# Gated cross-attention and quantised FFN block: folding the last hidden maximum into one reduction and splitting the final down-projection step by token halves

A Trainium2 kernel in raw Bass, reviewed for correctness before it was run.

## The reference

~~~python
import numpy as np
import jax
import jax.numpy as jnp
def _softmax(x, axis=-1):
    return jax.nn.softmax(x, axis=axis)
def _gelu(x):
    return jax.nn.gelu(x, approximate=True)
def _silu(x):
    return jax.nn.silu(x)
def _sigmoid(x):
    return jax.nn.sigmoid(x)
def _layernorm(x, axis=-1, eps=1e-05):
    m = jnp.mean(x, axis=axis, keepdims=True)
    v = jnp.var(x, axis=axis, keepdims=True)
    return (x - m) / jnp.sqrt(v + eps)
def _scatter_add(tgt, idx, src, axis=0):
    return tgt.at[idx].add(src)
def _segment_sum(src, seg, n):
    return jax.ops.segment_sum(src, seg, n)
kernel_name = 'mk_flamingo_gated_d1_seqx_r4_978543'
def setup_inputs(seed: int=0):
    np.random.seed(seed)
    _w = jnp.asarray
    def _rec_inputs():
        import jax
        import jax.numpy as jnp
        _rk = jax.random.key(seed)
        x = 7.22e-05 + 1 * jax.random.normal(jax.random.fold_in(_rk, 1), (8, 256, 256), jnp.float32)
        _lenS = 256 - jax.random.randint(jax.random.fold_in(_rk, 7), (8,), 0, max(1, 256 // 4) + 1, jnp.int32)
        _lenS2 = 256 - jax.random.randint(jax.random.fold_in(_rk, 8), (8,), 0, max(1, 256 // 4) + 1, jnp.int32)
        _ctx_1024P = jax.random.normal(jax.random.fold_in(_rk, 11), (8, 16, 256), jnp.float32)
        _ctx_1024c = jax.random.dirichlet(jax.random.fold_in(_rk, 511), 0.3 * jnp.ones((16,), jnp.float32), (8, 256))
        _ctx_1024t = jnp.einsum('bsk,bkd->bsd', _ctx_1024c, _ctx_1024P)
        _ctx_1024t = _ctx_1024t * jax.lax.rsqrt(jnp.mean(jnp.square(_ctx_1024t)) + 1e-12) * 0.953939
        ctx_1024 = 4.13588e-05 + 0.999923 * (_ctx_1024t + 0.3 * jax.random.normal(jax.random.fold_in(_rk, 611), (8, 256, 256), jnp.float32))
        _g = jax.random.normal(jax.random.fold_in(_rk, 9001), (2, 1), jnp.float32)
        _g = jnp.sign(_g) * jnp.maximum(jnp.abs(_g), 1.0) + (_g == 0) * 1.0
        g_xattn = _g[0]
        g_ffn = _g[1]
        return (x, ctx_1024, g_xattn, g_ffn)
    x, ctx_1024, g_xattn, g_ffn = _rec_inputs()
    def _L0_xattn_setup():
        import jax, jax.numpy as jnp
        import numpy as np
        SEQD, EMBD, HEAD = (512, 256, 256)
        BATCH = 4
        key = jax.random.key(seed)
        ks = jax.random.split(key, 6)
        q = jax.random.normal(ks[0], (BATCH, SEQD, EMBD), dtype=jnp.float32)
        k = jax.random.normal(ks[1], (BATCH, SEQD, EMBD), dtype=jnp.float32)
        v = jax.random.normal(ks[2], (BATCH, SEQD, EMBD), dtype=jnp.float32)
        s = 1.0 / np.sqrt(EMBD)
        Wq = jax.random.uniform(ks[3], (HEAD, EMBD), jnp.float32, -s, s)
        Wk = jax.random.uniform(ks[4], (HEAD, EMBD), jnp.float32, -s, s)
        Wv = jax.random.uniform(ks[5], (HEAD, EMBD), jnp.float32, -s, s)
        return {'q': q, 'k': k, 'v': v, 'Wq': Wq, 'Wk': Wk, 'Wv': Wv}
    _L0_xattn_all = _L0_xattn_setup()
    _L0_xattn_in = {k: v for k, v in _L0_xattn_all.items() if k in ('Wq', 'Wk', 'Wv')}
    del _L0_xattn_all
    def _L0_ffn_setup():
        import jax, jax.numpy as jnp
        import numpy as np
        QMAX = 127.0
        def _ste_round(v):
            return v + jax.lax.stop_gradient(jnp.round(v) - v)
        def _act_fake_quant(x, clip_factor):
            scale = jax.nn.sigmoid(clip_factor) * jnp.max(jnp.abs(x)) / QMAX
            return jnp.clip(_ste_round(x / scale), -QMAX - 1.0, QMAX) * scale
        def _weight_fake_quant(w):
            scale = jnp.max(jnp.abs(w), axis=1, keepdims=True) / QMAX
            return jnp.clip(_ste_round(w / scale), -QMAX - 1.0, QMAX) * scale
        key = jax.random.key(seed)
        k1, k2, k3, k4 = jax.random.split(key, 4)
        B, S, H, I = (8, 2048, 256, 704)
        return {'x': jax.random.normal(k1, (B, S, H), dtype=jnp.float32), 'clip_x': jnp.full((1,), 4.0, dtype=jnp.float32), 'clip_down': jnp.full((1,), 4.0, dtype=jnp.float32), 'w_gate': jax.random.normal(k2, (I, H), dtype=jnp.float32) * 0.02, 'w_up': jax.random.normal(k3, (I, H), dtype=jnp.float32) * 0.02, 'w_down': jax.random.normal(k4, (H, I), dtype=jnp.float32) * 0.02}
    _L0_ffn_all = _L0_ffn_setup()
    _L0_ffn_in = {k: v for k, v in _L0_ffn_all.items() if k in ('clip_x', 'clip_down', 'w_gate', 'w_up', 'w_down')}
    del _L0_ffn_all
    return {'x': x, 'ctx_1024': ctx_1024, 'g_xattn': g_xattn, 'g_ffn': g_ffn, 'L0_xattn_Wq': _L0_xattn_in['Wq'], 'L0_xattn_Wk': _L0_xattn_in['Wk'], 'L0_xattn_Wv': _L0_xattn_in['Wv'], 'L0_ffn_clip_x': _L0_ffn_in['clip_x'], 'L0_ffn_clip_down': _L0_ffn_in['clip_down'], 'L0_ffn_w_gate': _L0_ffn_in['w_gate'], 'L0_ffn_w_up': _L0_ffn_in['w_up'], 'L0_ffn_w_down': _L0_ffn_in['w_down']}
def reference(x, ctx_1024, g_xattn, g_ffn, L0_xattn_Wq, L0_xattn_Wk, L0_xattn_Wv, L0_ffn_clip_x, L0_ffn_clip_down, L0_ffn_w_gate, L0_ffn_w_up, L0_ffn_w_down):
    import jax
    import jax.numpy as jnp
    def _L0_xattn_ref(q, k, v, Wq, Wk, Wv):
        import jax, jax.numpy as jnp
        import numpy as np
        SEQD, EMBD, HEAD = (512, 256, 256)
        BATCH = 4
        seqd = q.shape[1]
        qh = jnp.einsum('bse,he->bsh', q, Wq)
        kh = jnp.einsum('bse,he->bsh', k, Wk)
        vh = jnp.einsum('bse,he->bsh', v, Wv)
        scores = jnp.einsum('bqh,bkh->bqk', qh, kh) / jnp.sqrt(jnp.float32(HEAD))
        causal = jnp.tril(jnp.ones((seqd, seqd), dtype=bool))
        scores = jnp.where(causal, scores, -jnp.inf)
        probs = jax.nn.softmax(scores, axis=1)
        return jnp.einsum('bqk,bkh->bqh', probs, vh)
    def _L0_ffn_ref(x, clip_x, clip_down, w_gate, w_up, w_down):
        import jax, jax.numpy as jnp
        import numpy as np
        QMAX = 127.0
        def _ste_round(v):
            return v + jax.lax.stop_gradient(jnp.round(v) - v)
        def _act_fake_quant(x, clip_factor):
            scale = jax.nn.sigmoid(clip_factor) * jnp.max(jnp.abs(x)) / QMAX
            return jnp.clip(_ste_round(x / scale), -QMAX - 1.0, QMAX) * scale
        def _weight_fake_quant(w):
            scale = jnp.max(jnp.abs(w), axis=1, keepdims=True) / QMAX
            return jnp.clip(_ste_round(w / scale), -QMAX - 1.0, QMAX) * scale
        xq = _act_fake_quant(x, clip_x[0])
        gate = jnp.einsum('bsh,ih->bsi', xq, _weight_fake_quant(w_gate))
        up = jnp.einsum('bsh,ih->bsi', xq, _weight_fake_quant(w_up))
        h = _act_fake_quant(jax.nn.silu(gate) * up, clip_down[0])
        return jnp.einsum('bsi,hi->bsh', h, _weight_fake_quant(w_down))
    x = x + jnp.tanh(g_xattn[0]) * _L0_xattn_ref(_layernorm(x, axis=-1), ctx_1024, ctx_1024, L0_xattn_Wq, L0_xattn_Wk, L0_xattn_Wv)
    x = x + jnp.tanh(g_ffn[0]) * _L0_ffn_ref(_layernorm(x, axis=-1), L0_ffn_clip_x, L0_ffn_clip_down, L0_ffn_w_gate, L0_ffn_w_up, L0_ffn_w_down)
    return x
_drawn_inputs = setup_inputs
def setup_inputs(seed=0):
    import zlib
    import numpy as np
    out = dict(_drawn_inputs(seed))
    spreads = {}
    factors = {}
    for name, (base, spread) in spreads.items():
        noise = np.random.default_rng([zlib.crc32(name.encode()), seed]).standard_normal(out[name].shape)
        drawn = base * np.exp(spread * noise) if base else spread * noise
        out[name] = jnp.asarray(drawn.astype(out[name].dtype))
    for name, factor in factors.items():
        out[name] = (out[name] * factor).astype(out[name].dtype)
    return out
~~~

## The kernel before

This version passed the check below.

Parts that the change does not touch are left out, as marked.

~~~python
from contextlib import ExitStack
import concourse.bass as bass
from concourse import mybir
P = 128
F32 = mybir.dt.float32
BF16 = mybir.dt.bfloat16
I16 = mybir.dt.int16
ALU = mybir.AluOpType
ACT = mybir.ActivationFunctionType
AX = mybir.AxisListType
B, S, D, I = 8, 256, 256, 704
KT = D // P
QT = S // P
NT = B * QT
HALF = B * S // 2
CH = 512
FULL = I // P
REST = I - FULL * P
SLOTS = FULL + 1
WD_BLOCKS = FULL + 2
STEPS = NT // 2
LAST = B - 1
HQ_BUFS = 3
WIDE_FROM = 4
QMAX = 127.0
LN_EPS = 1e-5
MASKED = -1e30
SCORE_SCALE = float(D) ** -0.5
WARM_AT_START = 10
WARM_BEFORE_MAX = 2
WARM_AT_BARRIER2 = 7
FIRST_SLOTS = 6
SECOND_ACT_SLOTS = 7
THIRD_ACT_SLOTS = 7
def gated_block(nc, x, xc_in, wq_in, wk_in, wvT_in, scalars_in, wgu_in, wd_in, spread, out):
    assert S == 256 and D == 256 and REST == P // 2 and B == 8 and HALF == 2 * CH
    with ExitStack() as stack:
        def sb(name, shape, dt=F32):
            return stack.enter_context(nc.sbuf_tensor(name, shape, dt))
        def sem(name):
            return stack.enter_context(nc.semaphore(name))
        xs = sb("xs", [P, NT, D])
        shared = sb("shared", [P, (2 * FULL + 1) * HALF])
        XC = B * 2 * KT * S
        xc = shared[:, 0:XC].rearrange("p (b n t s) -> p b n t s", b=B, n=2, t=KT)
        wgu = shared[:, XC:XC + SLOTS * 2 * D].rearrange("p (s n d) -> p s n d", s=SLOTS, n=2)
        hid = shared[:].rearrange("p (s n) -> p s n", n=HALF)
        wq_sb = sb("wq_sb", [P, KT, D])
        wk_sb = sb("wk_sb", [P, KT, D])
        wvT = sb("wvT", [P, KT, D])
        wvT_g = sb("wvT_g", [P, KT, D])
        wd = sb("wd", [P, KT, WD_BLOCKS * P])
        scalars = sb("scalars", [P, 4])
        tanh_g = sb("tanh_g", [P, 2])
        exp_clip = sb("exp_clip", [P, 2])
        one_exp = sb("one_exp", [P, 2])
        sig_clip = sb("sig_clip", [P, 2])
        clip_scale = sb("clip_scale", [P, 2])
        ident = sb("ident", [P, P])
        ident_bf = sb("ident_bf", [P, P], BF16)
        causal = sb("causal", [P, S])
        dense = nc.const_aps.tensor(1.0, (P, CH), BF16)
        ones = sb("ones", [P, P])
        minus_half = sb("minus_half", [P, QT])
        bnq = sb("bnq", [P, KT, 6])
        mvq = sb("mvq", [P, KT, 2])
        wq_c = sb("wq_c", [P, KT, D])
        a_sb = sb("a_sb", [P, KT, D])
        bn1 = sb("bn1", [P, B, QT, 6])
        bn2 = sb("bn2", [P, B, QT, 6])
        mv1 = sb("mv1", [P, B, QT, 2])
# ... lines 72 to 92 left out
        xmax_all = sb("xmax_all", [P, B - 2 + 2 * QT])
        wmax = sb("wmax", [P, SLOTS, 2])
        wscale = sb("wscale", [P, SLOTS, 2])
        winv = sb("winv", [P, SLOTS, 2])
        wgu_i16 = sb("wgu_i16", [P, 2, 2, D], I16)
        wgu_q = sb("wgu_q", [P, SLOTS, 2, D], BF16)
        wdmax = sb("wdmax", [P, KT])
        wdscale = sb("wdscale", [P, KT])
        wdinv = sb("wdinv", [P, KT])
        wd_i16 = sb("wd_i16", [P, KT, WD_BLOCKS * P], I16)
        wd_q = sb("wd_q", [P, KT, WD_BLOCKS * P], BF16)
        wguT = sb("wguT", [P, SLOTS, 2, KT, P], BF16)
        wdT = sb("wdT", [P, WD_BLOCKS, D], BF16)
        col_max = sb("col_max", [P, 2])
        clip_diag = sb("clip_diag", [P, 2, P])
        act_scale = sb("act_scale", [P, 2])
        act_inv = sb("act_inv", [P, 2])
        gu_scale = sb("gu_scale", [P, SLOTS, 2])
        ints = sb("ints", [P, HQ_BUFS * (2 * FULL + 1) * P], I16)
        xq_i16 = sb("xq_i16", [P, KT, B * S], I16)
        xq = sb("xq", [P, KT, B * S], BF16)
        silu0 = sb("silu0", [P, HALF])
        silu1 = [sb(f"silu1_{p}", [P, HALF]) for p in range(2)]
        up_sb = [sb(f"up_sb{p}", [P, HALF]) for p in range(2)]
        hmax = sb("hmax", [P, FULL + 1])
        out_scale = sb("out_scale", [P, KT])
        hq_i16 = [ints[:, p * (2 * FULL + 1) * P:(p + 1) * (2 * FULL + 1) * P].rearrange("p (s n) -> p s n", n=P)
                  for p in range(HQ_BUFS)]
        hq = [sb(f"hq{p}", [P, 2 * FULL + 1, P], BF16) for p in range(HQ_BUFS)]
        ps = stack.enter_context(nc.psum_tensor("ps", [P, 8, CH], F32))
        U, V0, V1, SC, AT, X2, RB, WT = range(8)
        VB = (V0, V1, WT, V0, V1, WT, V0, V1)
        TB = (U, V0, V1, SC, X2, WT, AT, RB)
        TURN_ORDER = (0, 1, 2, 4, 5, 3, 7, 6)
        def bank(n):
            return ps[:, n, :]
        def bank2(n):
            return ps[:, n, :].rearrange("p (t d) -> p t d", t=2)
        def inverse2(b):
            return rstd2[:, b] if b < LAST - 1 else xfactor[:, B - 2 + QT * (b - B + 2):B - 2 + QT * (b - B + 3)]
        def xn2_rows(b):
            return xn2[:, QT * b:QT * (b + 1), :]
        def turned(b):
            return TURN_ORDER.index(b) + 1
        def ctxT(b):
            return xc[:, b, 0]
        def xT(b):
            return xc[:, b, 1]
        def query_bank(b, f):
            return bank(SC)[:, 0:S] if b == 0 and f == 1 else bank2(U)[:, f, :]
        def values_bank(b, k):
            return bank2(X2 if b == LAST and k == 1 else VB[b])[:, k, :]
        x1T = xn2[:].rearrange("p t d -> p (t d)").rearrange("p (c t n) -> p c t n", c=STEPS, t=KT)
        X1T_BANKS = (4, 5, 6, 7, 0, 1, 2, 3)
        def down_half(c, t):
            if c in (0, STEPS - 1):
                return ps[:, 6 + t, 0:2 * P]
            return bank2(c - 1)[:, t, :]
# ... lines 151 to 232 left out
        hid_done = [sem(f"hid_done{h}") for h in range(2)]
        hmax_done = sem("hmax_done")
        out_scale_done = sem("out_scale_done")
        hq_int_act = sem("hq_int_act")
        hq_int_dve = sem("hq_int_dve")
        hq_int_pool = sem("hq_int_pool")
        hq_ready = sem("hq_ready")
        down_done = sem("down_done")
        res_done = sem("res_done")
        stored = sem("stored")
        X_GROUPS = ((0, 1), (1, 2), (2, 4), (4, 6), (6, 8))
# ... lines 244 to 247 left out
        def _(sp):
            def load_x(n):
                b0, b1 = X_GROUPS[n]
                sp.dma_start(xs[:, QT * b0:QT * b1, :], x[:, QT * b0:QT * b1, :]).then_inc(x_here[n], 16)
            def load_xc(b):
                sp.dma_start(xc[:, b], xc_in[b]).then_inc(xc_here[b - 2], 16)
            def load_wgu(n):
                sp.dma_start(wgu[:, 2 * n:2 * n + 2], wgu_in[:, 2 * n:2 * n + 2]).then_inc(wgu_here[n], 16)
            sp.dma_start(wq_sb[:, 0], wq_in[:, 0]).then_inc(wq_here[0], 16)
            sp.dma_start(wk_sb[:], wk_in).then_inc(wk_here, 16)
            sp.dma_start(ctxT(0), xc_in[0, :, 0]).then_inc(c_here[0], 16)
            sp.dma_start(xT(0)[:, 0], xc_in[0, :, 1, 0]).then_inc(xT0_here[0], 16)
            sp.dma_start(xT(1), xc_in[1, :, 1]).then_inc(xT1_here, 16)
            sp.dma_start(ctxT(1), xc_in[1, :, 0]).then_inc(c_here[1], 16)
            sp.wait_ge(wv_here, 16)
            load_x(2)
            load_xc(2)
# ... lines 265 to 268 left out
            load_xc(4)
            sp.dma_start(wd[:], wd_in).then_inc(wd_here, 16)
            load_xc(5)
            load_wgu(2)
            load_x(4)
            load_xc(6)
            load_xc(7)
            for b in range(WIDE_FROM, B):
                n = b - WIDE_FROM
                sp.wait_ge(rstd1_done, b + 1)
                sp.dma_start(spread[n], rstd1[:, b]).then_inc(spread_out, 16)
                sp.wait_ge(spread_out, 16 * (n + 1))
                everywhere = spread[n].rearrange("p t -> (p t)").unsqueeze(0).to_broadcast([P, P * QT])
                sp.dma_start(r_wide[:, n].rearrange("q p t -> q (p t)"), everywhere).then_inc(r_wide_here[n], 16)
            for s in range(SLOTS):
                sp.wait_ge(wgu_q_done, s + 1)
                sp.dma_start_transpose(wguT[:, s].rearrange("p n k i -> p (n k) i"),
                                       wgu_q[:, s].rearrange("p n d -> p (n d)")).then_inc(wguT_here, 16)
            sp.wait_ge(wd_q_done, 1)
            for t in range(KT):
                sp.dma_start_transpose(wdT[:, :, t * P:(t + 1) * P], wd_q[:, t]).then_inc(wdT_here, 16)
            for c in range(STEPS - 1):
                sp.wait_ge(res_done, c + 1)
                sp.dma_start(out[:, c], x1T[:, c]).then_inc(stored, 16)
            for t in range(KT):
                sp.wait_ge(res_done, STEPS + t)
                sp.dma_start(out[:, STEPS - 1, t], x1T[:, STEPS - 1, t]).then_inc(stored, 16)
            sp.wait_ge(stored, 16 * (STEPS + 1))
        @block.gpsimd
        def _(pool):
            nc.gpsimd.memset(ones[:], 1.0).then_inc(ones_set, 1)
            nc.gpsimd.memset(ident[:], 0.0).then_inc(zeroed, 1)
            nc.gpsimd.memset(causal[:], 0.0).then_inc(zeroed, 1)
            nc.gpsimd.memset(minus_half[:], -0.5).then_inc(consts, 1)
            pool.wait_ge(zeroed, 2)
            nc.gpsimd.affine_select(out=ident[:], in_=ident[:], compare_op=ALU.not_equal, fill=1.0, base=0,
                                    pattern=[[-1, P]], channel_multiplier=1).then_inc(consts, 1)
            nc.gpsimd.affine_select(out=causal[:, 0:P], in_=causal[:, 0:P], compare_op=ALU.is_ge, fill=MASKED, base=0,
                                    pattern=[[1, P]], channel_multiplier=-1).then_inc(consts, 1)
            pool.wait_ge(consts, 3)
            nc.gpsimd.tensor_copy(ident_bf[:], ident[:]).then_inc(consts, 1)
            nc.gpsimd.memset(xfactor[:], 1.0).then_inc(factors_set, 1)
            def inverse_deviation1(b):
                pool.wait_ge(mv1_done, b + 1)
                nc.gpsimd.tensor_scalar(var1[:, b], mv1[:, b, :, 1], LN_EPS, 1.0, ALU.add, ALU.mult).then_inc(
                    var1_done, 1)
                pool.wait_ge(var1_done, b + 1)
                nc.gpsimd.tensor_tensor(rstd1[:, b], var1[:, b], minus_half[:], ALU.pow).then_inc(rstd1_done, 1)
            def inverse_deviation2(b):
                pool.wait_ge(mv2_done, b + 1 if b < LAST else B + 1)
                nc.gpsimd.tensor_scalar(var2[:, b], mv2[:, b, :, 1], LN_EPS, 1.0, ALU.add, ALU.mult).then_inc(
                    var2_done, 1)
                pool.wait_ge(var2_done, b + 1)
# ... lines 322 to 324 left out
            def apply2(b):
                nc.gpsimd.tensor_scalar(neg_mean[:, b], mv2[:, b, :, 0], -1.0, 1.0, ALU.mult, ALU.mult).then_inc(
                    neg_mean_done, 1)
                pool.wait_ge(neg_mean_done, b + 1)
                pool.wait_ge(rstd2_done, b + 1)
                for t in range(QT):
                    last = nc.gpsimd.tensor_scalar(xn2[:, QT * b + t, :], xs[:, QT * b + t, :], neg_mean[:, b, t:t + 1],
                                                   rstd2[:, b, t:t + 1], ALU.add, ALU.mult)
                last.then_inc(xn2_ready, 1)
            for b in range(3):
# ... lines 335 to 337 left out
            nc.gpsimd.tensor_scalar(wvT_g[:].rearrange("p k d -> p (k d)"), wvT[:].rearrange("p k d -> p (k d)"),
                                    tanh_g[:, 0:1], 1.0, ALU.mult, ALU.mult).then_inc(wv_g_ready, 1)
            for b in range(B):
                if b == LAST - 1:
# ... lines 342 to 352 left out
            for b in (LAST - 1, LAST):
                pool.wait_ge(rstd2_done, b + 1)
                pool.wait_ge(neg_dev_done, QT * (b - LAST + 2))
                for t in range(QT):
                    last = nc.gpsimd.tensor_scalar(xn2[:, QT * b + t, :], neg_dev[:, QT * (b - LAST + 1) + t, :],
                                                   inverse2(b)[:, t:t + 1], -1.0, ALU.mult, ALU.mult)
                last.then_inc(xn2_ready, 1)
            pool.wait_ge(act_inv_done, 1)
            pool.wait_ge(xn2T_ready, 2)
            nc.gpsimd.tensor_scalar(xq_i16[:, :, 2 * CH:3 * CH], xn2T[:], act_inv[:, 0:1], 1.0, ALU.mult,
                                    ALU.mult).then_inc(xq_int_pool, 1)
            pool.wait_ge(act_scale_done, 1)
            nc.gpsimd.tensor_scalar(gu_scale[:].rearrange("p s n -> p (s n)"), wscale[:].rearrange("p s n -> p (s n)"),
                                    act_scale[:, 0:1], 1.0, ALU.mult, ALU.mult).then_inc(gu_scale_done, 1)
            for i in range(FULL):
                pool.wait_ge(silu_done[1], i + 1)
                pool.wait_ge(up_out_done, i + 1)
                nc.gpsimd.tensor_tensor(hid[:, 2 * i + 1, :], up_sb[i % 2][:], silu1[i % 2][:],
                                        ALU.mult).then_inc(hid_done[1], 1)
            pool.wait_ge(act_scale_done, 2)
            nc.gpsimd.tensor_scalar(out_scale[:], wdscale[:], act_scale[:, 1:2], tanh_g[:, 1:2], ALU.mult,
                                    ALU.mult).then_inc(out_scale_done, 1)
            pool.wait_ge(act_inv_done, 2)
            for c in (2, 3):
                pool.wait_ge(hq_ready, c - 1)
                nc.gpsimd.tensor_scalar(hq_i16[c % HQ_BUFS][:, THIRD_ACT_SLOTS:, :],
                                        hid[:, THIRD_ACT_SLOTS:, c * P:(c + 1) * P], act_inv[:, 1:2], 1.0, ALU.mult,
                                        ALU.mult).then_inc(hq_int_pool, 1)
        @block.tensor
        def _(pe):
# ... lines 383 to 427 left out
            def attend(b):
# ... lines 429 to 436 left out
                nc.tensor.matmul(bank2(AT)[:, 1, :], probs1[p][:], vh[p][:, 1, :], start=False,
                                 stop=True).then_inc(attn_done, 1)
            def transposes2(b):
                pe.wait_ge(xn2_ready, b + 1)
# ... lines 441 to 445 left out
            def spread_max(n, bk):
                pe.wait_ge(clip_diag_done, 2)
                pe.wait_ge(col_max_done, n + 1)
                nc.tensor.matmul(bank(bk)[:, 0:P], col_max[:, n:n + 1].to_broadcast([P, P]), clip_diag[:, n, :],
                                 start=True, stop=True).then_inc(max_spread, 1)
            warm_up(WARM_AT_START, AT)
            pe.wait_ge(wk_here, 16)
# ... lines 453 to 504 left out
            pe.wait_ge(vh_ready, QT * LAST + 1)
            nc.tensor.matmul(bank(RB)[:, 0:D], probs0[p][:, 0:P], vh[p][:, 0, :], start=False, stop=True).then_inc(
                attn_done, 1)
            nc.tensor.matmul(bank(SC)[:, 0:D], probs0[p][:, P:S], vh[p][:, 0, :], start=False, stop=False)
            pe.wait_ge(exp_done, B + 1)
            pe.wait_ge(vh_ready, QT * LAST + 2)
            nc.tensor.matmul(bank(SC)[:, 0:D], probs1[p][:], vh[p][:, 1, :], start=False, stop=True).then_inc(
                attn_done, 1)
            for b in (0, 1, 2, 4, 5):
# ... lines 514 to 521 left out
            transposes2(6)
            pe.wait_ge(wguT_here, 16 * SLOTS)
            def gate_banks_read(half):
                return silu_done[half]
# ... lines 526 to 532 left out
            def hidden(i, half):
                for g, (read, done) in enumerate(((gate_banks_read(half), gate_done[half]),
# ... lines 535 to 537 left out
                    for c in range(2):
                        for k in range(KT):
                            if i == 0 and g == 0:
                                gate_input(half, c, k)
                            col = (2 * half + c) * CH
                            last = nc.tensor.matmul(bank(4 * half + 2 * g + c), wguT[:, i, g, k, :],
                                                    xq[:, k, col:col + CH], start=(k == 0), stop=(k == KT - 1))
                    last.then_inc(done, 1)
# ... lines 546 to 552 left out
            for c in range(2):
                for g, done in enumerate((gate_done[0], up_done[0])):
                    for half in range(2):
                        rows = slice(half * REST, (half + 1) * REST)
                        for k in range(KT):
                            col = (2 * half + c) * CH
                            last = nc.tensor.matmul(ps[rows, 2 * g + c, :], wguT[:, FULL, g, k, rows],
                                                    xq[:, k, col:col + CH], start=(k == 0), stop=(k == KT - 1))
                    last.then_inc(done, 1)
            def turn_x1(c):
                for t in range(KT):
                    for half in range(2):
                        last = nc.tensor.transpose(bank(X1T_BANKS[c])[:, (2 * t + half) * P:(2 * t + half + 1) * P],
                                                   xs[:, STEPS * half + c, t * P:(t + 1) * P], ident[:])
                last.then_inc(x1_turned, 1)
            pe.wait_ge(silu_done[1], FULL)
# ... lines 569 to 581 left out
            keep_warm(WARM_AT_BARRIER2, 6)
            def down_products(c, t, slots):
                cols = slice(t * P, (t + 1) * P)
                for i in slots:
                    if i < FULL:
                        nc.tensor.matmul(down_half(c, t), wdT[:, i, cols],
                                         hq[c % HQ_BUFS][:, 2 * i:2 * i + 2, :].rearrange("p h n -> p (h n)"),
                                         start=(i == 0), stop=False)
                    else:
                        for half in range(2):
                            last = nc.tensor.matmul(down_half(c, t)[:, half * P:(half + 1) * P],
                                                    wdT[:, FULL + half, cols], hq[c % HQ_BUFS][:, 2 * FULL, :],
                                                    start=False, stop=(half == 1))
                        last.then_inc(down_done, 1)
            pe.wait_ge(wdT_here, 16 * KT)
            first = FIRST_SLOTS // 2
            for part, slots in enumerate((range(0, first), range(first, SLOTS))):
                pe.wait_ge(hq_ready, part + 1)
                for t in range(KT):
                    down_products(0, t, slots)
            for c in range(1, STEPS):
                pe.wait_ge(hq_ready, c + 2)
                if c < STEPS - 1:
                    pe.wait_ge(x1T_ready, min(c + 4, STEPS))
                else:
                    pe.wait_ge(res_done, 1)
                for t in range(KT):
                    down_products(c, t, range(SLOTS))
        @block.scalar
        def _(act):
            act.dma_start(wq_sb[:, 1], wq_in[:, 1]).then_inc(wq_here[1], 16)
            act.dma_start(xs[:, 0:QT, :], x[:, 0:QT, :]).then_inc(x_here[0], 16)
            act.dma_start(wvT[:], wvT_in).then_inc(wv_here, 16)
            act.dma_start(xT(0)[:, 1], xc_in[0, :, 1, 1]).then_inc(xT0_here[1], 16)
            act.dma_start(xs[:, QT:2 * QT, :], x[:, QT:2 * QT, :]).then_inc(x_here[1], 16)
            act.dma_start(scalars[:], scalars_in).then_inc(scalars_here, 16)
            def deviation_out(b):
                act.wait_ge(rb_done, b + 1)
                nc.scalar.copy(r_bc[b % 2][:], bank(RB)[:, 0:S]).then_inc(rbc_ready, 1)
            def exponentials(b):
                p = b % 2
                act.wait_ge(max_done, b + 1)
                first = nc.scalar.activation(probs0[p][:], neg_scores[p][:, 0:S], ACT.Exp, bias=neg_max[:, b, 0:1], scale=-1.0,
                                     accum_out=row_sum[:, b, 0:1])
                if b == LAST:
                    first.then_inc(exp_done, 1)
                    act.wait_ge(max_done, b + 2)
                nc.scalar.activation(probs1[p][:], neg_scores[p][:, S:S + P], ACT.Exp, bias=neg_max[:, b, 1:2],
                                     scale=-1.0, accum_out=row_sum[:, b, 1:2]).then_inc(exp_done, 1)
            def values_out(b):
                act.wait_ge(v_done, b + 1)
                act.wait_ge(inv_sum_done, b + 1)
# ... lines 634 to 653 left out
            def x1T_out(c):
                act.wait_ge(x1_turned, c + 1)
                nc.scalar.copy(x1T[:, c].rearrange("p t n -> p (t n)"), bank(X1T_BANKS[c])).then_inc(x1T_ready, 1)
            for e, bk in enumerate((X2, AT)):
                act.wait_ge(a_mm, e + 1)
# ... lines 659 to 740 left out
        def _(dve):
# ... lines 742 to 751 left out
            def scale_queries(b, f):
                dve.wait_ge(u_done, KT * b + f + 1)
                dve.wait_ge(rbc_ready, b + 1)
                nc.vector.tensor_tensor(uT[b % 2][:, f, :], query_bank(b, f), r_bc[b % 2][:],
                                        ALU.mult).then_inc(uT_ready, 1)
            def scale_queries_whole(b):
                dve.wait_ge(u_done, KT * (b + 1))
                if b < WIDE_FROM:
                    dve.wait_ge(rbc_ready, b + 1)
                    nc.vector.tensor_tensor(uT[b % 2][:], bank2(U), r_bc[b % 2][:].unsqueeze(1).to_broadcast([P, KT, S]),
                                            ALU.mult).then_inc(uT_ready, KT)
                else:
                    dve.wait_ge(r_wide_here[b - WIDE_FROM], 16)
                    r_rows = r_wide[:, b - WIDE_FROM].rearrange("q p t -> q t p")
                    nc.vector.tensor_tensor(uT[b % 2][:].rearrange("q f (t p) -> q f t p", t=QT),
                                            bank2(U).rearrange("q f (t p) -> q f t p", t=QT),
                                            r_rows.unsqueeze(1).to_broadcast([P, KT, QT, P]),
                                            ALU.mult).then_inc(uT_ready, KT)
            def row_max(b):
                dve.wait_ge(scores_done, b + 1)
# ... lines 772 to 781 left out
            def residual(b):
                dve.wait_ge(attn_done, b + 1)
                rows = xs[:, QT * b:QT * (b + 1), :].rearrange("p t d -> p (t d)")
                nc.vector.scalar_tensor_tensor(out=rows, in0=bank(AT), scalar=tanh_g[:, 0:1], in1=rows, op0=ALU.mult,
                                               op1=ALU.add).then_inc(x1_done, 1)
            def stats2(b):
                dve.wait_ge(x1_done, b + 1)
# ... lines 789 to 796 left out
            def largest2(b):
                dve.wait_ge(xn2_ready, b + 1)
                nc.vector.tensor_reduce(xmax[:, b:b + 1], xn2_rows(b).rearrange("p t d -> p (t d)"), AX.X, ALU.max,
                                        apply_absolute_value=True).then_inc(xmax_done, 1)
            def weight_max(n):
                dve.wait_ge(wgu_here[n], 16)
                nc.vector.tensor_reduce(wmax[:, 2 * n:2 * n + 2, :].rearrange("p s n -> p (s n)"),
                                        wgu[:, 2 * n:2 * n + 2].rearrange("p s n d -> p (s n) d"), AX.X, ALU.max,
                                        apply_absolute_value=True).then_inc(wmax_done, 1)
            def weight_scale(n):
                dve.wait_ge(wmax_done, n + 1)
                nc.vector.tensor_scalar(wscale[:, 2 * n:2 * n + 2], wmax[:, 2 * n:2 * n + 2], 1.0 / QMAX, None,
                                        ALU.mult).then_inc(wscale_done, 1)
                dve.wait_ge(wscale_done, n + 1)
                nc.vector.reciprocal(winv[:, 2 * n:2 * n + 2], wscale[:, 2 * n:2 * n + 2]).then_inc(winv_done, 1)
# ... lines 812 to 819 left out
            def down_weight_max(t):
                if t == 0:
                    dve.wait_ge(wd_here, 16)
                nc.vector.tensor_reduce(wdmax[:, t:t + 1], wd[:, t, 0:I], AX.X, ALU.max,
                                        apply_absolute_value=True).then_inc(wdmax_done, 1)
            def down_weight_scale():
                dve.wait_ge(wdmax_done, KT)
                nc.vector.tensor_scalar(wdscale[:], wdmax[:], 1.0 / QMAX, None, ALU.mult).then_inc(wdscale_done, KT)
                dve.wait_ge(wdscale_done, KT)
                nc.vector.reciprocal(wdinv[:], wdscale[:]).then_inc(wdinv_done, 1)
            def clip_scales():
                dve.wait_ge(exp_clip_done, 1)
                nc.vector.tensor_scalar(one_exp[:], exp_clip[:], 1.0, None, ALU.add).then_inc(clip_step, 1)
                dve.wait_ge(clip_step, 1)
                nc.vector.reciprocal(sig_clip[:], one_exp[:]).then_inc(clip_step, 1)
                dve.wait_ge(clip_step, 2)
                nc.vector.tensor_scalar(clip_scale[:], sig_clip[:], 1.0 / QMAX, None, ALU.mult).then_inc(clip_step, 1)
                dve.wait_ge(clip_step, 3)
                dve.wait_ge(consts, 2)
                for n in range(2):
                    nc.vector.tensor_scalar(clip_diag[:, n, :], ident[:], clip_scale[:, n:n + 1], None,
                                            ALU.mult).then_inc(clip_diag_done, 1)
            for b in range(2):
                stats1(b)
# ... lines 844 to 905 left out
            for n0, n1 in ((0, QT), (QT, QT + 1), (QT + 1, 2 * QT)):
                dve.wait_ge(neg_dev_done, n1)
                nc.vector.tensor_reduce(xmax[:, B - 2 + n0:B - 2 + n1], neg_dev[:, n0:n1, :], AX.X, ALU.max,
                                        apply_absolute_value=True).then_inc(xmax_done, n1 - n0)
            dve.wait_ge(xmax_done, B - 2 + 2 * QT)
            dve.wait_ge(rstd2_done, B)
            nc.vector.tensor_tensor_reduce(xmax_all[:], xmax[:], xfactor[:], 1.0, 0.0, ALU.mult, ALU.max,
                                           accum_out=col_max[:, 0:1]).then_inc(col_max_done, 1)
            def global_scale(n, bk):
                dve.wait_ge(max_spread, n + 1)
                nc.vector.tensor_reduce(act_scale[:, n:n + 1], bank(bk)[:, 0:P], AX.X, ALU.max).then_inc(
                    act_scale_done, 1)
                dve.wait_ge(act_scale_done, n + 1)
                nc.vector.reciprocal(act_inv[:, n:n + 1], act_scale[:, n:n + 1]).then_inc(act_inv_done, 1)
            global_scale(0, AT)
            def input_ints(b):
                dve.wait_ge(tr2_done, turned(b))
                nc.vector.tensor_scalar(xq_i16[:, :, b * S:(b + 1) * S], bank2(TB[b]), act_inv[:, 0:1], None,
                                        ALU.mult).then_inc(xq_int_dve, 1)
            def input_clip(k, c):
                cols = (slice(None), k, slice(c * CH, (c + 1) * CH))
                nc.vector.tensor_scalar(xq[cols], xq_i16[cols], QMAX, -QMAX - 1, ALU.min, ALU.max).then_inc(
                    xq_ready, 1)
            dve.wait_ge(act_inv_done, 1)
# ... lines 930 to 936 left out
            dve.wait_ge(xq_int_pool, 1)
            input_clip(slice(0, KT), 2)
            dve.wait_ge(xq_int_act, 4)
            input_clip(slice(0, KT), 3)
            def product(i):
                dve.wait_ge(up_done[0], i + 1)
                dve.wait_ge(silu_done[0], i + 1)
                nc.vector.scalar_tensor_tensor(
                    out=hid[:, 2 * i, :], in0=ps[:, 2:4, :].rearrange("p c n -> p (c n)"),
                    scalar=gu_scale[:, i, 1:2], in1=silu0[:], op0=ALU.mult, op1=ALU.mult).then_inc(hid_done[0], 1)
            def largest_hidden(n, first, count):
                nc.vector.tensor_reduce(hmax[:, n:n + 1],
                                        hid[:, first:first + count, :].rearrange("p s n -> p (s n)"), AX.X, ALU.max,
                                        apply_absolute_value=True).then_inc(hmax_done, 1)
            dve.wait_ge(gu_scale_done, 1)
            product(0)
            dve.wait_ge(hid_done[0], 1)
            largest_hidden(0, 0, 1)
            for i in range(1, FULL):
                product(i)
                dve.wait_ge(hid_done[1], i)
                dve.wait_ge(hid_done[0], i + 1)
                largest_hidden(i, 2 * i - 1, 2)
            for c in range(2):
                cols = slice(c * CH, (c + 1) * CH)
                dve.wait_ge(up_done[0], FULL + c + 1)
                dve.wait_ge(silu_done[0], FULL + c + 1)
                nc.vector.scalar_tensor_tensor(out=hid[:, 2 * FULL, cols], in0=bank(2 + c),
                                               scalar=gu_scale[:, FULL, 1:2], in1=silu0[:, cols], op0=ALU.mult,
                                               op1=ALU.mult).then_inc(hid_done[0], 1)
            dve.wait_ge(hid_done[1], FULL)
            dve.wait_ge(hid_done[0], FULL + 2)
            largest_hidden(FULL, 2 * FULL - 1, 2)
            dve.wait_ge(hmax_done, FULL + 1)
            nc.vector.tensor_reduce(col_max[:, 1:2], hmax[:], AX.X, ALU.max).then_inc(col_max_done, 1)
            global_scale(1, 7)
            dve.wait_ge(act_inv_done, 2)
            def hidden_ints(c, s0, s1):
                nc.vector.tensor_scalar(hq_i16[c % HQ_BUFS][:, s0:s1, :], hid[:, s0:s1, c * P:(c + 1) * P],
                                        act_inv[:, 1:2], None, ALU.mult).then_inc(hq_int_dve, 1)
            def hidden_clip(c, s0, s1):
                nc.vector.tensor_scalar(hq[c % HQ_BUFS][:, s0:s1, :], hq_i16[c % HQ_BUFS][:, s0:s1, :], QMAX, -QMAX - 1,
                                        ALU.min, ALU.max).then_inc(hq_ready, 1)
            def finish(c, t):
                return nc.vector.scalar_tensor_tensor(out=x1T[:, c, t, :], in0=down_half(c, t),
                                                      scalar=out_scale[:, t:t + 1], in1=x1T[:, c, t, :], op0=ALU.mult,
                                                      op1=ALU.add)
            def finish_step(c):
                dve.wait_ge(down_done, KT * (c + 1))
                dve.wait_ge(x1T_ready, c + 1)
                for t in range(KT):
                    last = finish(c, t)
                last.then_inc(res_done, 1)
            hidden_ints(0, 3, FIRST_SLOTS)
            hidden_ints(0, FIRST_SLOTS + 3, 2 * FULL + 1)
            dve.wait_ge(hq_int_dve, 1)
            dve.wait_ge(hq_int_act, 1)
            hidden_clip(0, 0, FIRST_SLOTS)
            hidden_ints(1, SECOND_ACT_SLOTS, 2 * FULL + 1)
            dve.wait_ge(hq_int_dve, 2)
            dve.wait_ge(hq_int_act, 2)
            hidden_clip(0, FIRST_SLOTS, 2 * FULL + 1)
            dve.wait_ge(hq_int_dve, 3)
            dve.wait_ge(hq_int_act, 3)
            hidden_clip(1, 0, 2 * FULL + 1)
            dve.wait_ge(out_scale_done, 1)
            for c in range(2, STEPS):
                dve.wait_ge(hq_int_act, c + 2)
                if c <= HQ_BUFS:
                    dve.wait_ge(hq_int_pool, c - 1)
                if c >= HQ_BUFS:
                    dve.wait_ge(down_done, KT * (c - HQ_BUFS + 1))
                hidden_clip(c, 0, 2 * FULL + 1)
                finish_step(c - 2)
            finish_step(STEPS - 2)
            dve.wait_ge(x1T_ready, STEPS)
            for t in range(KT):
                dve.wait_ge(down_done, KT * (STEPS - 1) + t + 1)
                finish(STEPS - 1, t).then_inc(res_done, 1)
def kernel(**inputs):
    import numpy as np
    import concourse.bacc as bacc
    from concourse.bass_utils import run_bass_kernel_spmd
    given = {name: np.ascontiguousarray(value) for name, value in inputs.items()}
    def turned(a):
        return a.transpose(0, 2, 1).reshape(B, KT, P, S).transpose(0, 2, 1, 3)
    def by_rows(a):
        return a.reshape(KT, P, D).transpose(1, 0, 2)
    def slots(a):
        rest = a[FULL * P:I]
        return np.concatenate([a[0:FULL * P], rest, rest]).reshape(SLOTS, P, D).transpose(1, 0, 2)
    down = given["L0_ffn_w_down"].reshape(KT, P, I).transpose(1, 0, 2)
    none = np.zeros((P, KT, P - REST), np.float32)
    scalars = np.concatenate([given[name].reshape(1) for name in
                              ("g_xattn", "g_ffn", "L0_ffn_clip_x", "L0_ffn_clip_down")])
    arrays = {
        "x": given["x"].reshape(NT, P, D).transpose(1, 0, 2),
        "xc": np.stack([turned(given["ctx_1024"]), turned(given["x"])], axis=2),
        "wq": by_rows(given["L0_xattn_Wq"]),
        "wk": by_rows(given["L0_xattn_Wk"]),
        "wvT": by_rows(given["L0_xattn_Wv"].T),
        "scalars": np.broadcast_to(scalars, (P, 4)),
        "wgu": np.stack([slots(given["L0_ffn_w_gate"]), slots(given["L0_ffn_w_up"])], axis=2),
        "wd": np.concatenate([down, none, none, down[:, :, FULL * P:I]], axis=2),
    }
    arrays = {f"in_{name}": np.ascontiguousarray(a) for name, a in arrays.items()}
    nc = bacc.Bacc("TRN2", target_bir_lowering=False, num_devices=1)
    args = [nc.dram_tensor(name, a.shape, mybir.dt.from_np(a.dtype), kind="ExternalInput").ap()
            for name, a in arrays.items()]
    spread = nc.dram_tensor("spread", (B - WIDE_FROM, P, QT), F32).ap()
    out = nc.dram_tensor("out_0", (P, STEPS, 2, D), F32, kind="ExternalOutput").ap()
    gated_block(nc, *args, spread, out)
    r = run_bass_kernel_spmd(nc, [arrays], core_ids=[0])
    packed = np.asarray(r.results[0]["out_0"])
    packed = packed.reshape(P, STEPS, KT, 2, P).transpose(3, 1, 4, 2, 0)
    return np.ascontiguousarray(packed).reshape(np.shape(inputs["x"]))
~~~

## The change

The change shortens two serial stretches at the end of the kernel. The partial hidden maxima now sit directly behind `hid` in `shared`, so one `tensor_reduce` over the last two hidden slots and the five partial maxima replaces two dependent reductions. In the last down-projection step, the second output half is computed as two 128-token groups, each with its own `down_done` increment. The vector engine can then apply scale and residual to the first tokens while TensorE computes the rest.

~~~diff
--- before.py
+++ after.py
@@ -39,13 +39,14 @@
             return stack.enter_context(nc.sbuf_tensor(name, shape, dt))
         def sem(name):
             return stack.enter_context(nc.semaphore(name))
         xs = sb("xs", [P, NT, D])
-        shared = sb("shared", [P, (2 * FULL + 1) * HALF])
+        shared = sb("shared", [P, (2 * FULL + 1) * HALF + FULL])
         XC = B * 2 * KT * S
         xc = shared[:, 0:XC].rearrange("p (b n t s) -> p b n t s", b=B, n=2, t=KT)
         wgu = shared[:, XC:XC + SLOTS * 2 * D].rearrange("p (s n d) -> p s n d", s=SLOTS, n=2)
-        hid = shared[:].rearrange("p (s n) -> p s n", n=HALF)
+        hid = shared[:, 0:(2 * FULL + 1) * HALF].rearrange("p (s n) -> p s n", n=HALF)
+        hmax = shared[:, (2 * FULL + 1) * HALF:]
         wq_sb = sb("wq_sb", [P, KT, D])
         wk_sb = sb("wk_sb", [P, KT, D])
         wvT = sb("wvT", [P, KT, D])
         wvT_g = sb("wvT_g", [P, KT, D])
@@ -113,9 +114,8 @@
         xq = sb("xq", [P, KT, B * S], BF16)
         silu0 = sb("silu0", [P, HALF])
         silu1 = [sb(f"silu1_{p}", [P, HALF]) for p in range(2)]
         up_sb = [sb(f"up_sb{p}", [P, HALF]) for p in range(2)]
-        hmax = sb("hmax", [P, FULL + 1])
         out_scale = sb("out_scale", [P, KT])
         hq_i16 = [ints[:, p * (2 * FULL + 1) * P:(p + 1) * (2 * FULL + 1) * P].rearrange("p (s n) -> p s n", n=P)
                   for p in range(HQ_BUFS)]
         hq = [sb(f"hq{p}", [P, 2 * FULL + 1, P], BF16) for p in range(HQ_BUFS)]
@@ -290,9 +290,9 @@
             for c in range(STEPS - 1):
                 sp.wait_ge(res_done, c + 1)
                 sp.dma_start(out[:, c], x1T[:, c]).then_inc(stored, 16)
             for t in range(KT):
-                sp.wait_ge(res_done, STEPS + t)
+                sp.wait_ge(res_done, STEPS + 2 * t)
                 sp.dma_start(out[:, STEPS - 1, t], x1T[:, STEPS - 1, t]).then_inc(stored, 16)
             sp.wait_ge(stored, 16 * (STEPS + 1))
         @block.gpsimd
         def _(pool):
@@ -604,10 +604,18 @@
                 if c < STEPS - 1:
                     pe.wait_ge(x1T_ready, min(c + 4, STEPS))
                 else:
                     pe.wait_ge(res_done, 1)
-                for t in range(KT):
-                    down_products(c, t, range(SLOTS))
+                down_products(c, 0, range(SLOTS))
+                if c < STEPS - 1:
+                    down_products(c, 1, range(SLOTS))
+            for half in range(2):
+                tokens = slice(half * P, (half + 1) * P)
+                for i in range(FULL):
+                    nc.tensor.matmul(down_half(STEPS - 1, 1)[:, tokens], wdT[:, i, P:D],
+                                     hq[(STEPS - 1) % HQ_BUFS][:, 2 * i + half, :], start=(i == 0), stop=False)
+                nc.tensor.matmul(down_half(STEPS - 1, 1)[:, tokens], wdT[:, FULL + half, P:D],
+                                 hq[(STEPS - 1) % HQ_BUFS][:, 2 * FULL, :], start=False, stop=True).then_inc(down_done, 1)
         @block.scalar
         def _(act):
             act.dma_start(wq_sb[:, 1], wq_in[:, 1]).then_inc(wq_here[1], 16)
             act.dma_start(xs[:, 0:QT, :], x[:, 0:QT, :]).then_inc(x_here[0], 16)
@@ -965,11 +973,11 @@
                                                scalar=gu_scale[:, FULL, 1:2], in1=silu0[:, cols], op0=ALU.mult,
                                                op1=ALU.mult).then_inc(hid_done[0], 1)
             dve.wait_ge(hid_done[1], FULL)
             dve.wait_ge(hid_done[0], FULL + 2)
-            largest_hidden(FULL, 2 * FULL - 1, 2)
-            dve.wait_ge(hmax_done, FULL + 1)
-            nc.vector.tensor_reduce(col_max[:, 1:2], hmax[:], AX.X, ALU.max).then_inc(col_max_done, 1)
+            dve.wait_ge(hmax_done, FULL)
+            nc.vector.tensor_reduce(col_max[:, 1:2], shared[:, (2 * FULL - 1) * HALF:], AX.X, ALU.max,
+                                    apply_absolute_value=True).then_inc(col_max_done, 1)
             global_scale(1, 7)
             dve.wait_ge(act_inv_done, 2)
             def hidden_ints(c, s0, s1):
                 nc.vector.tensor_scalar(hq_i16[c % HQ_BUFS][:, s0:s1, :], hid[:, s0:s1, c * P:(c + 1) * P],
@@ -1009,11 +1017,16 @@
                 hidden_clip(c, 0, 2 * FULL + 1)
                 finish_step(c - 2)
             finish_step(STEPS - 2)
             dve.wait_ge(x1T_ready, STEPS)
-            for t in range(KT):
-                dve.wait_ge(down_done, KT * (STEPS - 1) + t + 1)
-                finish(STEPS - 1, t).then_inc(res_done, 1)
+            dve.wait_ge(down_done, KT * (STEPS - 1) + 1)
+            finish(STEPS - 1, 0).then_inc(res_done, 1)
+            for half in range(2):
+                tokens = slice(half * P, (half + 1) * P)
+                dve.wait_ge(down_done, KT * (STEPS - 1) + half + 2)
+                nc.vector.scalar_tensor_tensor(out=x1T[:, STEPS - 1, 1, tokens], in0=down_half(STEPS - 1, 1)[:, tokens],
+                                               scalar=out_scale[:, 1:2], in1=x1T[:, STEPS - 1, 1, tokens], op0=ALU.mult,
+                                               op1=ALU.add).then_inc(res_done, 1)
 def kernel(**inputs):
     import numpy as np
     import concourse.bacc as bacc
     from concourse.bass_utils import run_bass_kernel_spmd
~~~

## The check

The check is the build for the chip, then a run in the instruction-level simulator with its race detector on. The run must end, and the outputs must be finite and agree with the reference within bounds. The ways it can end:

A. it passes
B. a data race: two accesses to the same memory (SBUF, PSUM or DRAM) that nothing orders, a PSUM bank conflict among them
C. a semaphore race: a wait that different increments can meet, or an increment or clear that is not ordered with a wait and can change what the wait sees
D. deadlock or hang: instructions wait on each other for ever, whether the build finds the cycle, the simulator stops, or the run times out
E. NaN or inf turns up in an output or on the way
F. wrong values: finite, but they differ from the reference by more than the check allows
G. a read of memory that was never written or still holds another tile's data, or an access out of bounds
H. the build refuses the kernel: no space, an operand or instruction that the hardware rules do not allow, or a check of the builder such as low-precision accumulation
I. the chip stops the program with an error

## The review, before the run

**Risk 1: bank 7 in the last step.** `down_half(7, 1)` is `ps[:, 6 + t, 0:2 * P]` with t=1, so it is bank 7, columns 0 to 255. The new PE loop writes columns 0:128 with six matmuls and increments `down_done`. It then goes straight on to six matmuls into columns 128:256 of the same bank, with no wait between the halves.

DVE waits with `dve.wait_ge(down_done, KT * (STEPS - 1) + half + 2)`. For half 0 that is 16, which the first group meets. DVE then reads `in0=down_half(STEPS - 1, 1)[:, tokens]` from bank 7 on all 128 partitions. The half-1 matmuls come after that increment in PE order, and DVE does not wait for 17 until its next instruction. Nothing orders the half-0 read against the half-1 writes.

The bytes are disjoint, but the bank and quadrants are the same. The Trainium skill's PSUM page says that a TensorE write and a VectorE read of one bank and quadrant collide even at disjoint columns, and that the chip does not arbitrate. The first half-1 matmul also has `start=True`, whose effect covers the whole 2 KiB bank.

The old code avoided this everywhere it is visible:
- Steps 1 to 6 keep both t halves in one bank, but `finish_step` waits for `KT * (c + 1)`, so both are complete.
- Steps 0 and 7 give each t its own bank. The old per-t wait therefore read bank 6 while PE wrote bank 7.
- `query_bank` moves (0, 1) to SC, and `values_bank` moves the last k=1 to X2.

The new split is the one visible place where a bank is read while still being filled. This is the place that deserves the least trust.

**Counts, `down_done`.** Step 0 gives 2, steps 1 to 6 give 12, step 7 t=0 gives 1 and the halves give 2, for 17 in all. DVE waits 14 for step 6, then 15, 16 and 17. Safe.

**Counts, `res_done`.** `finish_step(0..6)` gives 7, then 8, 9 and 10 follow. SP waits `STEPS + 2 * t`, which is 8 and 10. `stored` still has nine DMAs. Safe.

**Counts, `hmax_done`.** There are five increments, from n=0 to 4, against `wait_ge(hmax_done, FULL)`. No visible wait still asks for six. Safe.

**Reuse.** Bank 7 last held step 0 t=1. PE still waits `res_done` 1 before step 7, so that read is finished. `hq[7 % 3]` is waited for with `hq_ready` 9 and never rewritten. Safe.

**Indices of the split.** Half h reads `hq[..., 2 * i + half, :]`, which matches the old `(h n)` flattening. `wdT[:, i, P:D]` is t=1, and `wdT[:, FULL + half, P:D]` is the zero-padded block of that half. The x1T columns match. Clearing the bits for half 1 leaves half 0's data, as two groups per bank already did in steps 1 to 6. Values are right.

**The reduction.** `shared` has 11·1024+5 columns. `wgu` ends at 8192+3072=11264, exactly before `hmax`, so no load overlaps it. The partial maxima cover slot 0 and slots 1 to 8. The final reduce starts at column 9·1024 and takes slots 9 and 10 plus the five maxima. All 2053 columns are written and waited for: `hid_done[1]` 5, `hid_done[0]` 7, `hmax_done` 5. The absolute value leaves the non-negative maxima unchanged. Safe.

**Space and operands.** `shared` grows by 20 bytes per partition and the 24-byte `hmax` goes away. The matmuls are bf16 to fp32 with N=128, and each DVE instruction has one PSUM tensor input. Safe.

**Deadlock.** PE waits for nothing new, and all DVE waits are reachable.

Chances: A 0.13, B 0.80, C 0.01, D 0.01, E 0.01, F 0.01, G 0.01, H 0.01, I 0.01.
Forecast: B

## The result

The version failed with a data race.

~~~text
PsumBankConflict: PSUM bank conflict (core 0): DVE READ(ps) and the earlier PE WRITE(ps) both use PSUM bank 7, partitions 0-31, and nothing orders them: the earlier instruction is PE instruction #432 and engine DVE is only synchronized with PE instructions through #426. Two engines may not access one 2048-byte PSUM bank within the same 32-partition quadrant at the same time, reads included and whether or not their bytes overlap (here partitions 0-127 on PE and 0-127 on DVE): the bank is one single-ported RAM per partition and the hardware does not arbitrate. On trn2 the NEFF runs to completion and NRT reports TRAINIUM_NC_ERROR_TYPE_PSUM_COLLISION (NRT_EXEC_COMPLETED_WITH_ERR, code 1004), a colliding read can return corrupted data and a colliding Activation or DVE write is mostly dropped; measured for every pairing of a PE write, an Activation read or write and a DVE read or write in one block, clean across quadrants and across banks. Order the two with a semaphore wait, or put them on different banks. (neuron-cc's scheduler fences such pairs, in a pass concourse does not run; Tile serializes the accesses to each PSUM bank.)
Prior Instruction I-851 :  PE Matmult out=[dt.float32@ps_set+3712:[[4096, 128], [1, 128]]] in=[dt.bfloat16@hq1_set+1280:[[1408, 128], [1, 128]], dt.bfloat16@wdT_set+1664:[[1792, 128], [1, 128]]] start_tensor_calc=False stop_tensor_calc=True tile_size=(128, 128) tile_position=(0, 0)  update:S[down_done]++1
Current Instruction I-1449 : DVE TensorScalarPtr wait:S[down_done]>=16 out=[dt.float32@xn2_set+3840:[[4096, 128], [1, 128]]] in=[dt.float32@ps_set+3584:[[4096, 128], [1, 128]], dt.float32@out_scale_set+1:[[2, 128], [1, 1]], dt.float32@xn2_set+3840:[[4096, 128], [1, 128]]] op0=AluOpType.mult reverse0=False op1=AluOpType.add reverse1=False apply_transpose=False is_tensor_scalar_addr=False is_scalar_tensor_tensor=True is_tensor_tensor_scan=False negate_second_output=False  update:S[res_done]++1
~~~

## The repair

A later version passed the same check. Against the failing version:

~~~diff
--- before.py
+++ after.py
@@ -142,18 +142,20 @@
             return bank(SC)[:, 0:S] if b == 0 and f == 1 else bank2(U)[:, f, :]
         def values_bank(b, k):
             return bank2(X2 if b == LAST and k == 1 else VB[b])[:, k, :]
         x1T = xn2[:].rearrange("p t d -> p (t d)").rearrange("p (c t n) -> p c t n", c=STEPS, t=KT)
         X1T_BANKS = (4, 5, 6, 7, 0, 1, 2, 3)
         def down_half(c, t):
             if c in (0, STEPS - 1):
                 return ps[:, 6 + t, 0:2 * P]
             return bank2(c - 1)[:, t, :]
+        def last_half(half):
+            return ps[:, 7 if half == 0 else 0, 0:P]
         wq_here = [sem(f"wq_here{h}") for h in range(KT)]
         wk_here = sem("wk_here")
         wv_here = sem("wv_here")
         wv_g_ready = sem("wv_g_ready")
         scalars_here = sem("scalars_here")
         c_here = [sem(f"c_here{b}") for b in range(2)]
         xT0_here = [sem(f"xT0_here{e}") for e in range(KT)]
         xT1_here = sem("xT1_here")
         xc_here = [sem(f"xc_here{b}") for b in range(2, B)]
@@ -598,28 +600,27 @@
             for part, slots in enumerate((range(0, first), range(first, SLOTS))):
                 pe.wait_ge(hq_ready, part + 1)
                 for t in range(KT):
                     down_products(0, t, slots)
             for c in range(1, STEPS):
                 pe.wait_ge(hq_ready, c + 2)
                 if c < STEPS - 1:
                     pe.wait_ge(x1T_ready, min(c + 4, STEPS))
                 else:
-                    pe.wait_ge(res_done, 1)
+                    pe.wait_ge(res_done, 2)
                 down_products(c, 0, range(SLOTS))
                 if c < STEPS - 1:
                     down_products(c, 1, range(SLOTS))
             for half in range(2):
-                tokens = slice(half * P, (half + 1) * P)
                 for i in range(FULL):
-                    nc.tensor.matmul(down_half(STEPS - 1, 1)[:, tokens], wdT[:, i, P:D],
+                    nc.tensor.matmul(last_half(half), wdT[:, i, P:D],
                                      hq[(STEPS - 1) % HQ_BUFS][:, 2 * i + half, :], start=(i == 0), stop=False)
-                nc.tensor.matmul(down_half(STEPS - 1, 1)[:, tokens], wdT[:, FULL + half, P:D],
+                nc.tensor.matmul(last_half(half), wdT[:, FULL + half, P:D],
                                  hq[(STEPS - 1) % HQ_BUFS][:, 2 * FULL, :], start=False, stop=True).then_inc(down_done, 1)
         @block.scalar
         def _(act):
             act.dma_start(wq_sb[:, 1], wq_in[:, 1]).then_inc(wq_here[1], 16)
             act.dma_start(xs[:, 0:QT, :], x[:, 0:QT, :]).then_inc(x_here[0], 16)
             act.dma_start(wvT[:], wvT_in).then_inc(wv_here, 16)
             act.dma_start(xT(0)[:, 1], xc_in[0, :, 1, 1]).then_inc(xT0_here[1], 16)
             act.dma_start(xs[:, QT:2 * QT, :], x[:, QT:2 * QT, :]).then_inc(x_here[1], 16)
             act.dma_start(scalars[:], scalars_in).then_inc(scalars_here, 16)
@@ -1017,19 +1018,19 @@
                 hidden_clip(c, 0, 2 * FULL + 1)
                 finish_step(c - 2)
             finish_step(STEPS - 2)
             dve.wait_ge(x1T_ready, STEPS)
             dve.wait_ge(down_done, KT * (STEPS - 1) + 1)
             finish(STEPS - 1, 0).then_inc(res_done, 1)
             for half in range(2):
                 tokens = slice(half * P, (half + 1) * P)
                 dve.wait_ge(down_done, KT * (STEPS - 1) + half + 2)
-                nc.vector.scalar_tensor_tensor(out=x1T[:, STEPS - 1, 1, tokens], in0=down_half(STEPS - 1, 1)[:, tokens],
+                nc.vector.scalar_tensor_tensor(out=x1T[:, STEPS - 1, 1, tokens], in0=last_half(half),
                                                scalar=out_scale[:, 1:2], in1=x1T[:, STEPS - 1, 1, tokens], op0=ALU.mult,
                                                op1=ALU.add).then_inc(res_done, 1)
 def kernel(**inputs):
     import numpy as np
     import concourse.bacc as bacc
     from concourse.bass_utils import run_bass_kernel_spmd
     given = {name: np.ascontiguousarray(value) for name, value in inputs.items()}
     def turned(a):
         return a.transpose(0, 2, 1).reshape(B, KT, P, S).transpose(0, 2, 1, 3)
~~~

## Which parts matter

Each of these was run through the same check:

- only the part of the repair at lines 151 to 151 (from `wq_here = [sem(f"wq_here{h}") for h in range(KT)]`) of the failing version: failed with a data race, as before
- only the part of the repair at lines 607 to 607 (from `pe.wait_ge(res_done, 1)`) of the failing version: failed with a data race, as before
- the repair without its part at lines 607 to 607 (from `pe.wait_ge(res_done, 1)`) of the failing version: passed the check
- the repair without its part at lines 612 to 616 (from `tokens = slice(half * P, (half + 1) * P)`) of the failing version: failed with a data race, as before
- the repair without its part at lines 1026 to 1026 (from `nc.vector.scalar_tensor_tensor(out=x1T[:, STEPS - 1, 1, tokens], in0=d`) of the failing version: passed the check

## Why

**The fault.** In the last down-projection step, `down_half(STEPS - 1, 1)` is `ps[:, 6 + t, 0:2 * P]` with t=1, so it is bank 7. The new PE loop fills that bank in two groups of six matmuls. Half 0 writes columns 0:128 and half 1 writes columns 128:256. Each group ends in `.then_inc(down_done, 1)`, and PE waits for nothing between them.

Steps 0 to 6 bring `down_done` to 14, t=0 of step 7 makes it 15, half 0 makes it 16 and half 1 makes it 17. DVE waits with `dve.wait_ge(down_done, KT * (STEPS - 1) + half + 2)`, which is 16 for half 0. It then reads `down_half(STEPS - 1, 1)[:, tokens]` in bank 7 while the half-1 group may still be writing that bank.

The tool message fits number for number:
- The DVE instruction waits `S[down_done]>=16` and reads `ps_set+3584`, which is 7·512, the half-0 columns.
- The PE instruction writes `ps_set+3712`, which is 3584+128, the half-1 columns.
- Its weights start at `wdT_set+1664` = 6·256+128, which is `wdT[:, FULL + 1, P:D]`. It is therefore the last matmul of half 1.
- DVE is synchronised through #426 and the conflict is with #432. The difference is the six matmuls of half 1.

The columns are disjoint, but the rule goes by bank and quadrant. The earlier kernel split its last wait by t, and its two t halves lay in banks 6 and 7.

**The repair.** `last_half` sends half 0 to bank 7 and half 1 to bank 0. While DVE reads bank 7, PE writes bank 0. This cures the fault and keeps the overlap.

- **Definition of `last_half` (line 151).** Alone it fails as before, since nothing uses it.
- **PE lines 612 to 616.** These remove the race. Without them the repair fails as before, because PE still writes both halves into bank 7.
- **`pe.wait_ge(res_done, 2)` (line 607).** It guards bank 0, which step 1 used last. It is not needed here: without it the repair passes, and alone it does not help. PE already waits `hq_ready` 9, which `hidden_clip(7, ...)` raises, and that comes after `finish_step(1)` in DVE order.
- **DVE line 1026.** The repair passes without it, yet the line is needed for right values. Without it DVE reads half 1 from bank 7, columns 128:256, which the repaired PE code no longer writes. By the code, those columns still hold the half-1, t=1 product of step 0. So 128 features of 128 tokens, 1/32 of the output, would get the feed-forward term of other tokens.

That last run shows that the value comparison did not catch this error. The feed-forward term is probably small beside x, with weights drawn at 0.02, but the bounds are not shown, so this is an inference.

**No part in the fault.** The `hmax` move into `shared`, the merged reduction and the `STEPS + 2 * t` wait stand unchanged in the passing version.

**Not settled.** No run shows the failing version's output values. The definition and the PE lines together, without the other two parts, were not run. Making DVE wait for 17 before its half-0 read should also order the pair, at the cost of the overlap; not run.

## On a chip

Yes, it can do harm on a chip: where the half-0 read and a half-1 write overlap in time, the run can end with a collision error (1004) and the read can return wrong data. This rests on the Trainium skill's PSUM page, which measured a TensorE write against a VectorE read of one bank and quadrant, disjoint columns included, and on the tool message. How often the two would overlap in this kernel is not shown.

## The review in hindsight

The review was right. The deciding step was to put the new wait beside the PE loop: 16 is met by the first group, and "Nothing orders the half-0 read against the half-1 writes." It then applied the bank-and-quadrant rule instead of stopping at "The bytes are disjoint". Its count of six half-1 matmuls is the gap between #426 and #432.

Its comparison with steps 0 to 7 of the old code also helped. It showed that the earlier per-t wait of step 7 went with a separate bank for each t, and that the change split the wait without splitting the bank.

"Values are right" rests on its reading of the indices and of the bit clearing, not on a run. The failing run stopped at the race, and the partial repair without line 1026 shows that the comparison can miss an error in this region.

## What to carry to other kernels

When a change lets a consumer start on part of a PSUM result, check that the part still being computed lies in another bank or in other quadrants; disjoint columns of one bank are not enough. Count the semaphore value at which the read starts, and list the matmuls that follow that increment into the same bank. When a result moves to a new bank, move writer and reader together and confirm this by reading the code: here a version whose reader kept the old bank still passed the value check.
